# FFN sign weights stored as 8-bit floats, with their conversion moved to the Vector engine and a new scratch tile

A Trainium2 kernel in raw Bass, reviewed for correctness before it was run.

## The reference

~~~python
import numpy as np
import jax
import jax.numpy as jnp
def _softmax(x, axis=-1):
    return jax.nn.softmax(x, axis=axis)
def _gelu(x):
    return jax.nn.gelu(x, approximate=True)
def _silu(x):
    return jax.nn.silu(x)
def _sigmoid(x):
    return jax.nn.sigmoid(x)
def _layernorm(x, axis=-1, eps=1e-05):
    m = jnp.mean(x, axis=axis, keepdims=True)
    v = jnp.var(x, axis=axis, keepdims=True)
    return (x - m) / jnp.sqrt(v + eps)
def _scatter_add(tgt, idx, src, axis=0):
    return tgt.at[idx].add(src)
def _segment_sum(src, seg, n):
    return jax.ops.segment_sum(src, seg, n)
kernel_name = 'mk_prb_d1_jaxref_r4_ea4e85'
def setup_inputs(seed: int=0):
    np.random.seed(seed)
    _w = jnp.asarray
    def _L0_attn_setup():
        import jax, jax.numpy as jnp
        import numpy as np
        INFTY_APPROX = 1e+30
        ROTARY_BASE = 10000.0
        D_HEAD = 128
        def rope(x, base=ROTARY_BASE):
            *_, length, width = x.shape
            half = width // 2
            positions = jnp.arange(length)[:, None].astype(jnp.float32)
            ang_freqs = jnp.power(base, -jnp.arange(half) / half)[None, :]
            radians = positions * ang_freqs
            cos = jnp.cos(radians).astype(x.dtype)[None, None]
            sin = jnp.sin(radians).astype(x.dtype)[None, None]
            even, odd = jnp.split(x, 2, axis=-1)
            return jnp.concatenate([even * cos - odd * sin, even * sin + odd * cos], axis=-1)
        key = jax.random.key(seed)
        ks = jax.random.split(key, 5)
        B, T, M, H, D = (2, 512, 256, 8, D_HEAD)
        x = jax.random.normal(ks[0], (B, T, M), dtype=jnp.float32)
        scale = M ** (-0.5)
        wq = jax.random.normal(ks[1], (M, H, D), dtype=jnp.float32) * scale
        wk = jax.random.normal(ks[2], (M, H, D), dtype=jnp.float32) * scale
        wv = jax.random.normal(ks[3], (M, H, D), dtype=jnp.float32) * scale
        wo = jax.random.normal(ks[4], (H, D, M), dtype=jnp.float32) * scale
        return {'x': x, 'wq': wq, 'wk': wk, 'wv': wv, 'wo': wo}
    _L0_attn_in = _L0_attn_setup()
    def _L0_ffn_setup():
        import jax, jax.numpy as jnp
        import numpy as np
        import math
        D_IN = 256
        FEATURES = (1024, 1024, 256)
        BATCH, SEQ = (8, 512)
        def _conn_dense(kernel_bool, x):
            w = jnp.where(kernel_bool, jnp.float32(1.0), jnp.float32(-1.0))
            return x @ w
        key = jax.random.key(seed)
        kx, kk0, kk1, kk2 = jax.random.split(key, 4)
        x = jax.random.normal(kx, (BATCH, SEQ, D_IN), dtype=jnp.float32)
        k0 = jax.random.randint(kk0, (2 * D_IN, FEATURES[0]), 0, 2).astype(jnp.bool_)
        k1 = jax.random.randint(kk1, (FEATURES[0], FEATURES[1]), 0, 2).astype(jnp.bool_)
        k2 = jax.random.randint(kk2, (FEATURES[1], FEATURES[2]), 0, 2).astype(jnp.bool_)
        s0 = jnp.asarray(1.0 / math.sqrt(2 * D_IN), dtype=jnp.float32)
        s1 = jnp.asarray(1.0 / math.sqrt(FEATURES[0]), dtype=jnp.float32)
        s2 = jnp.asarray(1.0 / math.sqrt(FEATURES[1]), dtype=jnp.float32)
        return {'x': x, 'k0': k0, 'k1': k1, 'k2': k2, 's0': s0, 's1': s1, 's2': s2}
    _L0_ffn_in = _L0_ffn_setup()
    _d = {'L0_attn_x': _L0_attn_in['x'], 'L0_attn_wq': _L0_attn_in['wq'], 'L0_attn_wk': _L0_attn_in['wk'], 'L0_attn_wv': _L0_attn_in['wv'], 'L0_attn_wo': _L0_attn_in['wo'], 'L0_ffn_k0': _L0_ffn_in['k0'], 'L0_ffn_k1': _L0_ffn_in['k1'], 'L0_ffn_k2': _L0_ffn_in['k2'], 'L0_ffn_s0': _L0_ffn_in['s0'], 'L0_ffn_s1': _L0_ffn_in['s1'], 'L0_ffn_s2': _L0_ffn_in['s2']}
    _x0 = _d['L0_attn_x']
    _d['L0_attn_x'] = jax.random.normal(jax.random.fold_in(jax.random.key(seed), 1), (16, 512, 256), dtype=_x0.dtype)
    del _x0
    return _d
def reference(L0_attn_x, L0_attn_wq, L0_attn_wk, L0_attn_wv, L0_attn_wo, L0_ffn_k0, L0_ffn_k1, L0_ffn_k2, L0_ffn_s0, L0_ffn_s1, L0_ffn_s2):
    def _L0_attn_ref(x, wq, wk, wv, wo):
        import jax, jax.numpy as jnp
        import numpy as np
        INFTY_APPROX = 1e+30
        ROTARY_BASE = 10000.0
        D_HEAD = 128
        def rope(x, base=ROTARY_BASE):
            *_, length, width = x.shape
            half = width // 2
            positions = jnp.arange(length)[:, None].astype(jnp.float32)
            ang_freqs = jnp.power(base, -jnp.arange(half) / half)[None, :]
            radians = positions * ang_freqs
            cos = jnp.cos(radians).astype(x.dtype)[None, None]
            sin = jnp.sin(radians).astype(x.dtype)[None, None]
            even, odd = jnp.split(x, 2, axis=-1)
            return jnp.concatenate([even * cos - odd * sin, even * sin + odd * cos], axis=-1)
        B, T, M = x.shape
        q = jnp.einsum('bim,mhd->bhid', x, wq)
        k = jnp.einsum('bim,mhd->bhid', x, wk)
        v = jnp.einsum('bim,mhd->bhid', x, wv)
        q = rope(q)
        k = rope(k)
        s = jnp.einsum('bhid,bhjd->bhij', q, k) / jnp.asarray(D_HEAD, q.dtype)
        i = jnp.arange(T)[:, None]
        j = jnp.arange(T)[None, :]
        mask = (i < j)[None, None]
        s = s - jnp.asarray(INFTY_APPROX, s.dtype) * mask
        p = jax.nn.softmax(s, axis=-1)
        o = jnp.einsum('bhij,bhjd->bhid', p, v)
        return jnp.einsum('bhid,hdm->bim', o, wo)
    def _L0_ffn_ref(x, k0, k1, k2, s0, s1, s2):
        import jax, jax.numpy as jnp
        import numpy as np
        import math
        D_IN = 256
        FEATURES = (1024, 1024, 256)
        BATCH, SEQ = (8, 512)
        def _conn_dense(kernel_bool, x):
            w = jnp.where(kernel_bool, jnp.float32(1.0), jnp.float32(-1.0))
            return x @ w
        h = jnp.concatenate([x, -x], axis=-1)
        h = s0 * _conn_dense(k0, h)
        h = jax.nn.relu(h) * 2
        h = s1 * _conn_dense(k1, h)
        h = jax.nn.relu(h) * 2
        h = s2 * _conn_dense(k2, h)
        return h
    x = L0_attn_x
    xn = _layernorm(x, axis=-1)
    x = x + _L0_attn_ref(xn, L0_attn_wq, L0_attn_wk, L0_attn_wv, L0_attn_wo) + _L0_ffn_ref(xn, L0_ffn_k0, L0_ffn_k1, L0_ffn_k2, L0_ffn_s0, L0_ffn_s1, L0_ffn_s2)
    return x
_drawn_inputs = setup_inputs
def setup_inputs(seed=0):
    import zlib
    import numpy as np
    out = dict(_drawn_inputs(seed))
    spreads = {}
    factors = {'L0_attn_wq': 6.468, 'L0_attn_wk': 6.515}
    for name, (base, spread) in spreads.items():
        noise = np.random.default_rng([zlib.crc32(name.encode()), seed]).standard_normal(out[name].shape)
        drawn = base * np.exp(spread * noise) if base else spread * noise
        out[name] = jnp.asarray(drawn.astype(out[name].dtype))
    for name, factor in factors.items():
        out[name] = (out[name] * factor).astype(out[name].dtype)
    return out
~~~

## The kernel before

This version passed the check below.

~~~python
from contextlib import ExitStack
import concourse.bass as bass
from concourse import mybir
F32 = mybir.dt.float32
F16 = mybir.dt.float16
I32 = mybir.dt.int32
U8 = mybir.dt.uint8
ALU = mybir.AluOpType
ACT = mybir.ActivationFunctionType
AX = mybir.AxisListType
NB = 16
T = 512
M = 256
H = 8
G = NB * H
EPS = 1e-5
HI, LO = 0, 1
WIDTH = [128 * (i + 1) for i in range(4)]
S_OFF = {3: 0, 2: 512, 0: 896, 1: 1024}
S_FILLS = [(3,), (2, 0), (1,)]
SQUARE = {3: (0, 0, 4), 2: (0, 1, 4), 1: (1, 0, 2), 0: (1, 1, 2)}
SQ_AT = [0, 2048]
SQ_SIZE = [1024, 512]
PV_RUNS = [(0, 0, 2, 4), (1, 0, 2, 4), (2, 0, 2, 4), (3, 0, 3, 4), (0, 1, 0, 2), (1, 1, 1, 2)]
ORING = 10
TRING = 3
FIRST = 2
LAST = ((-1, range(0, 5)), (0, range(5, 7)), (1, range(7, 8)))
DELAY = dict(hi=0, lo=10, swap=2, straight=8, crossed=8, qhi=22, qhi_w=11, qlo=32, bias=0, exp=10, exp_i=0,
             inv=22, high=24, high_i=5, low=38, low_i=3, turned=42, x_hi=40, x_lo=50, x_turned=61)
class Queue:
    def __init__(self, sem):
        self.items, self.sem, self.count, self.seen = [], sem, 0, {}
    def wait(self, *events):
        for sem, value in events:
            if self.seen.get(id(sem), 0) < value:
                self.seen[id(sem)] = value
                self.items.append(lambda e, s=sem, v=value: e.wait_ge(s, v))
    def put(self, make, signal=True):
        if not signal:
            self.items.append(make)
            return None
        self.count += 1
        self.items.append(lambda e: make(e).then_inc(self.sem, 1))
        return (self.sem, self.count)
    def dma(self, make, sem, value):
        self.items.append(lambda e: make(e).then_inc(sem, 16))
        return (sem, value)
    def play(self, e):
        for item in self.items:
            item(e)
def block_kernel(nc, x, wq, wk, wv, wo, k0, k1, k2, s3, cosT, sinT, out):
    ctx = ExitStack()
    with ctx:
        def sb(name, shape, dt=F32):
            return ctx.enter_context(nc.sbuf_tensor(name, shape, dt))
        def sem(name):
            return ctx.enter_context(nc.semaphore(name))
        W = {n: sb("w" + n, [128, 2, 2048], F16) for n in "qkvo"}
        W0 = sb("w0", [128, 2, 1024], F16)
        W1 = sb("w1", [128, 8, 1024], F16)
        W2 = sb("w2", [128, 8, 256], F16)
        COS = sb("cos", [128, T])
        SIN = sb("sin", [128, T])
        MASK = sb("mask", [128, T])
        ID = sb("ident", [128, 128])
        X = sb("xnat", [128, 2, 4, M])
        XP = sb("xp", [128, 2, 4, M], F16)
        XT = sb("xT", [128, 2, 2, 4, 2, 128], F16)
        QK = sb("qk", [128, 2, 4, T], F16)
        TA = sb("ta", [128, TRING, T])
        TB = sb("tb", [128, TRING, T])
        V = sb("v", [128, 2, 4, 1024], F16)
        O = sb("o", [128, ORING, 2, T], F16)
        P = sb("p", [128, 2, 1280])
        PH = sb("ph", [128, 2, 3072], F16)
        PT = sb("pt", [128, 2, 24, 128], F16)
        H0 = sb("h0", [128, 2, 8, T], F16)
        H1 = sb("h1", [128, 2, 8, T], F16)
        BN = sb("bn", [128, 2, 4, 6])
        MV = sb("mv", [128, 2, 4, 2])
        VE = sb("ve", [128, 2, 4])
        RS = sb("rs", [128, 2, 4])
        HALF = sb("half", [128, 4])
        MX = sb("mx", [128, 4, 4])
        NM = sb("nm", [128, 4, 4])
        SM = sb("sm", [128, 4, 4])
        RI = sb("ri", [128, 4, 4])
        RK = sb("rk", [128, 4, 4])
        S3 = sb("s3", [128, 3])
        DG = sb("dg", [128, 4])
        AR = sb("ar", [128, 4])
        P2 = sb("p2", [128, 4])
        KN = sb("kn", [128, 4])
        SG = sb("sg", [128, 8])
        SC = sb("sc", [128, 8])
        AM = P[:, 1, 0:256].rearrange("p (i n) -> p i n", i=2)
        ONES = P[:, 1, 256:384]
        BANK = [ctx.enter_context(nc.psum_tensor(f"bank{i}", [128, 512], F32)) for i in range(8)]
        def xn(b):
            if b == 0:
                return XP[:].rearrange("p s t m -> p (s t m)").bitcast(F32).rearrange("p (t m) -> p t m", t=4)
            return XT[:, b % 2].rearrange("p s t c n -> p (s t c n)").bitcast(F32).rearrange("p (t m) -> p t m", t=4)
        stage = {
            "q": V[:, 0].rearrange("p a b -> p (a b)").bitcast(F32),
            "k": V[:, 1].rearrange("p a b -> p (a b)").bitcast(F32),
            "v": PH[:].rearrange("p r n -> p (r n)")[:, 0:4096].bitcast(F32),
            "o": O[:, 4:8].rearrange("p a b c -> p (a b c)").bitcast(F32),
        }
        stage3 = {n: v.rearrange("p (c n) -> p c n", c=1 if n == "o" else 2) for n, v in stage.items()}
        K1S = O[:, 0:4].rearrange("p a b c -> p (a b c)").bitcast(U8)
        K0S = O[:, 4:6].rearrange("p a b c -> p (a b c)").bitcast(U8)
        K2S = O[:, 8:9].rearrange("p a b c -> p (a b c)").bitcast(U8)
        pe, dve, act, pool = (Queue(sem("s_" + n)) for n in ("pe", "dve", "act", "pool"))
        sp = Queue(None)
        s_w = {n: sem("s_w" + n) for n in "qkvo"}
        s_k = [sem(f"s_k{i}") for i in range(3)]
        s_cos, s_sin, s_s3 = sem("s_cos"), sem("s_sin"), sem("s_s3")
        s_xt = sem("s_xt")
        s_x = [sem("s_x0"), sem("s_x1")]
        s_first = sem("s_first")
        s_pt = [sem("s_pt0"), sem("s_pt1")]
        s_out = [[sem(f"s_out{i}{f}") for f in range(2)] for i in range(2)]
        done = {}
        def x_load(b):
            if b >= 2:
                for f in range(2):
                    sp.wait(done["out", b - 2, f])
            src = x[b].rearrange("(t p) m -> p t m", p=128)
            done["x", b] = sp.dma(lambda e: e.dma_start(X[:, b % 2], src), s_x[b % 2], 16 * (b // 2 + 1))
        def w_load(n, src):
            done["w_in", n] = sp.dma(lambda e: e.dma_start(stage3[n] if n != "o" else stage[n].rearrange("p (h m) -> p h m", h=H), src),
                                     s_w[n], 16)
        def k_load(i, dst, src):
            done["k_in", i] = sp.dma(lambda e: e.dma_start(
                dst.bitcast(I32).rearrange("p (c n) -> p c n", c=src.shape[0] // 128),
                src.rearrange("(c p) n -> p c n", p=128)), s_k[i], 16)
        first = x[0].rearrange("(t p) m -> p t m", p=128)
        done["x_first"] = sp.dma(lambda e: e.dma_start(X[:, 0, 0:2], first[:, 0:2]), s_first, 16)
        done["x", 0] = sp.dma(lambda e: e.dma_start(X[:, 0, 2:4], first[:, 2:4]), s_x[0], 16)
        done["s3"] = sp.dma(lambda e: e.dma_start(S3[:], s3), s_s3, 16)
        k_load(0, K0S, k0)
        k_load(1, K1S, k1)
        w_load("q", wq.rearrange("(c p) h d -> p c (h d)", p=128))
        w_load("k", wk.rearrange("(c p) h d -> p c (h d)", p=128))
        done["cos"] = sp.dma(lambda e: e.dma_start(COS[:], cosT), s_cos, 16)
        done["sin"] = sp.dma(lambda e: e.dma_start(SIN[:], sinT), s_sin, 16)
        k_load(2, K2S, k2)
        w_load("v", wv.rearrange("(c p) h d -> p c (h d)", p=128))
        x_load(1)
        def last_load():
            sp.wait(done["k0_diff", 0], done["k0_diff", 1])
            w_load("o", wo.rearrange("h d m -> d h m"))
        c = pool.put(lambda e: e.memset(ID[:], 0.0))
        m = pool.put(lambda e: e.memset(MASK[:], 0.0))
        done["am_zero"] = pool.put(lambda e: e.memset(AM, 0.0))
        done["ones"] = pool.put(lambda e: e.memset(ONES, 1.0))
        done["half"] = pool.put(lambda e: e.memset(HALF[:], -0.5))
        pool.wait(c)
        done["ident"] = pool.put(lambda e: e.affine_select(
            out=ID[:], in_=ID[:], compare_op=ALU.not_equal, fill=1.0, base=0,
            pattern=[[-1, 128]], channel_multiplier=1))
        pool.wait(m)
        done["mask"] = pool.put(lambda e: e.affine_select(
            out=MASK[:, 384:512], in_=MASK[:, 384:512], compare_op=ALU.is_ge, fill=-1e30, base=0,
            pattern=[[-1, 128]], channel_multiplier=1))
        def pads():
            pool.wait(done["W", "v", 0], done["W", "v", 1])
            for r in range(2):
                for i in (2, 0):
                    for s in (HI, LO):
                        q, row, n = SQUARE[i]
                        a = SQ_AT[q] + s * SQ_SIZE[q] + row * n * 128 + WIDTH[i]
                        done["pad"] = pool.put(lambda e, r=r, a=a: e.memset(PH[:, r, a:a + 128], 0.0))
        def norm(b):
            r = b % 2
            if b == 0:
                dve.wait(done["x_first"])
            else:
                dve.wait(done["x", b])
            for t in range(4):
                if b == 0 and t == 2:
                    dve.wait(done["x", b])
                bn = dve.put(lambda e, t=t: e.bn_stats(BN[:, r, t, :], X[:, r, t, :]))
            dve.wait(bn)
            for t in range(4):
                mv = dve.put(lambda e, t=t: e.bn_aggr(MV[:, r, t, :], BN[:, r, t, :]))
            dve.wait(mv)
            ve = dve.put(lambda e: e.tensor_scalar(VE[:, r, :], MV[:, r, :, 1], EPS, 2.0 ** -12, ALU.add, ALU.mult))
            pool.wait(ve, done["half"])
            done["rstd", b] = pool.put(lambda e: e.tensor_tensor(RS[:, r, :], VE[:, r, :], HALF[:], ALU.pow))
        def norm_apply(b):
            r = b % 2
            dve.wait(done["rstd", b])
            if b >= 2:
                dve.wait(done["qk", 8 * b - 9, 1], done["v", b - 2, 1, 3], done["l0", b - 2, 7])
            for t in range(4):
                done["xn", b] = done["xn", b, t] = dve.put(lambda e, t=t: e.tensor_scalar(
                    xn(b)[:, t, :], X[:, r, t, :], MV[:, r, t, 0:1], RS[:, r, t:t + 1], ALU.subtract, ALU.mult))
        def largest(i, n):
            dve.wait(done["w_in", n], done["am_zero"])
            done["largest", i] = dve.put(lambda e: e.tensor_reduce(AM[:, i // 2, i % 2:i % 2 + 1], stage3[n], AX.XY, ALU.max,
                                                                   apply_absolute_value=True))
        def turn_largest(i):
            pe.wait(done["largest", i], done["largest", i + 1], done["am_zero"], done["ident"])
            f = Fill(("am", i))
            f.mm((0, 128), AM[:, i // 2], ID[:], True, True)
            f.end([("am_max", i)])
            dve.wait(done[f.key])
            done["am_max", i] = dve.put(lambda e: e.tensor_reduce(AR[:, i:i + 1], f.ps[:, 0:128], AX.X, ALU.max))
        def powers(i, least):
            dve.wait(done["am_max", i])
            a = dve.put(lambda e: e.tensor_scalar(AR[:, i:i + 1], AR[:, i:i + 1], least, None, ALU.max))
            dve.wait(a)
            a = dve.put(lambda e: e.tensor_scalar(AR[:, i + 1:i + 2].bitcast(I32), AR[:, i:i + 1].bitcast(I32),
                                                  0x7F800000, None, ALU.bitwise_and))
            dve.wait(a)
            a = dve.put(lambda e: e.tensor_scalar(DG[:, i:i + 2], ID[:, 0:2], AR[:, i + 1:i + 2], 2.0 ** -6,
                                                  ALU.mult, ALU.mult))
            pe.wait(a, done["ones"])
            f = Fill(("p2", i))
            f.mm((0, 2), ONES, DG[:, i:i + 2], True, True)
            f.end([("KN", i)])
            dve.wait(done[f.key])
            a = dve.put(lambda e: e.tensor_scalar(P2[:, i:i + 2], f.ps[:, 0:2], 1.0, None, ALU.mult))
            dve.wait(a)
            done["KN", i] = dve.put(lambda e: e.reciprocal(KN[:, i:i + 2], P2[:, i:i + 2]))
        def split_w(n, i, part, parts):
            c = 1 if n == "o" else 2
            w = 2048 // c // parts
            src = stage3[n][:, :, part * w:part * w + w]
            dst = [W[n][:, s, :].rearrange("p (c n) -> p c n", c=c)[:, :, part * w:part * w + w] for s in (HI, LO)]
            act.wait(done["KN", i - i % 2], done["w_in", n])
            hi = act.put(lambda e: e.activation(dst[HI], src, ACT.Copy, scale=KN[:, i:i + 1]))
            dve.wait(hi)
            done["W", n, part] = dve.put(lambda e: e.scalar_tensor_tensor(
                dst[LO], src, KN[:, i:i + 1], dst[HI], ALU.mult, ALU.subtract))
        def signs():
            dve.wait(done["s3"])
            a = dve.put(lambda e: e.tensor_scalar(SG[:, 0:3], S3[:], 0.0, None, ALU.is_ge))
            dve.wait(a)
            done["signs"] = dve.put(lambda e: e.tensor_scalar(SG[:, 0:3], SG[:, 0:3], 2.0, -1.0, ALU.mult, ALU.add))
        def ffn_scales():
            dve.wait(done["signs"])
            dve.put(lambda e: e.tensor_scalar(SG[:, 3:4], SG[:, 1:2], 2.0 ** -8, None, ALU.mult))
            dve.put(lambda e: e.tensor_scalar(SG[:, 4:5], SG[:, 1:2], -2.0 ** -9, None, ALU.mult))
            a = dve.put(lambda e: e.tensor_tensor(SC[:, 2:4], S3[:, 0:2], SG[:, 0:2], ALU.mult))
            done["k1_signs"] = a
            dve.wait(a)
            a = dve.put(lambda e: e.tensor_scalar(SC[:, 4:5], SC[:, 2:3], SC[:, 3:4], 64.0, ALU.mult, ALU.mult))
            dve.wait(a)
            done["ffn_scale"] = dve.put(lambda e: e.tensor_scalar(SC[:, 5:6], SC[:, 4:5], S3[:, 2:3], None, ALU.mult))
        def halves(v, half):
            return v.rearrange("p (c n) -> p c n", c=2)[:, :, half * 512:half * 512 + 512]
        def subtract_k0(half):
            dve.wait(done["k_in", 0])
            done["k0_diff", half] = dve.put(lambda e: e.tensor_tensor(
                W0[:, :, half * 512:half * 512 + 512], halves(K0S[:, 0:2048], half), halves(K0S[:, 2048:4096], half),
                ALU.subtract))
        def sign_k0(half):
            act.wait(done["k0_diff", half], done["signs"])
            w0 = W0[:, :, half * 512:half * 512 + 512]
            done["W0", half] = act.put(lambda e: e.activation(w0, w0, ACT.Copy, scale=SG[:, 0:1]))
        def convert_k1(q, first, last):
            q.wait(done["k1_signs"], done["k_in", 1])
            for n in range(first, last):
                src = K1S[:, n * 1024:(n + 1) * 1024]
                if q is pool:
                    done["W1", n] = q.put(lambda e, n=n, src=src: e.tensor_scalar(
                        W1[:, n, :], src, SG[:, 3:4], SG[:, 4:5], ALU.mult, ALU.add))
                else:
                    done["W1", n] = q.put(lambda e, n=n, src=src: e.activation(
                        W1[:, n, :], src, ACT.Identity, scale=SG[:, 3:4], bias=SG[:, 4:5]))
        def convert_k2():
            pool.wait(done["k_in", 2])
            done["W2"] = pool.put(lambda e: e.tensor_scalar(
                W2[:].rearrange("p c n -> p (c n)"), K2S[:, 0:2048], 2.0, -1.0, ALU.mult, ALU.add))
        fills = [0]
        users = [[] for _ in range(8)]
        clock = [0.0]
        later = []
        def at(delay, fn):
            later.append((clock[0] + delay, fn))
            later.sort(key=lambda item: item[0])
        def run_due():
            while later and later[0][0] <= clock[0]:
                later.pop(0)[1]()
        def need(key):
            while key not in done:
                later.pop(0)[1]()
            return done[key]
        class Fill:
            def __init__(self, key):
                self.bank = fills[0] % 8
                fills[0] += 1
                self.ps = BANK[self.bank]
                for k in users[self.bank]:
                    pe.wait(need(k))
                self.key, self.todo = key, []
            def mm(self, cols, lhsT, rhs, start, stop):
                self.todo.append(lambda e: e.matmul(self.ps[:, cols[0]:cols[1]], lhsT, rhs, start=start, stop=stop))
                clock[0] += max(cols[1] - cols[0], 128) / 512
            def turn(self, cols, src):
                self.todo.append(lambda e: e.transpose(self.ps[:, cols[0]:cols[1]], src, ID[:]))
                clock[0] += 0.4
            def wait(self, *events):
                self.todo.append(events)
            def begin(self, count=None):
                for make in self.todo[:count]:
                    if isinstance(make, tuple):
                        pe.wait(*make)
                    else:
                        pe.put(make, signal=False)
                self.todo = self.todo[count:] if count else []
            def end(self, read_by):
                self.begin(-1)
                done[self.key] = pe.put(self.todo[-1])
                users[self.bank] = read_by
            def group(self, cols, pairs):
                for n, (l, r) in enumerate(pairs):
                    self.mm(cols, l, r, n == 0, n == len(pairs) - 1)
        def split(f, hi_out, lo_out, hi_key, lo_key, scale=1.0, relu=False, free=(), cols=(0, 512)):
            src = f.ps[:, cols[0]:cols[1]]
            if len(hi_out.shape) == 3:
                src = src.rearrange("p (t n) -> p t n", n=hi_out.shape[2])
            def hi():
                act.wait(done[f.key], *[need(k) for k in free])
                func = ACT.Relu if relu else ACT.Copy
                done[hi_key] = act.put(lambda e: e.activation(hi_out, src, func, scale=scale))
            def lo():
                dve.wait(done[hi_key])
                if relu:
                    done[lo_key] = dve.put(lambda e: e.scalar_tensor_tensor(lo_out, src, 0.0, hi_out, ALU.max,
                                                                            ALU.subtract))
                else:
                    done[lo_key] = dve.put(lambda e: e.scalar_tensor_tensor(lo_out, src, scale, hi_out, ALU.mult,
                                                                            ALU.subtract))
            at(DELAY["hi"], hi)
            at(DELAY["lo"], lo)
        def three(a, b):
            return [(a(HI), b(HI)), (a(HI), b(LO)), (a(LO), b(HI))]
        def first_T():
            pe.wait(done["ident"])
            fs = [Fill(("T", c)) for c in range(2)]
            for t in range(4):
                pe.wait(done["xn", 0, t])
                for c, f in enumerate(fs):
                    f.turn((t * 128, t * 128 + 128), xn(0)[:, t, c * 128:c * 128 + 128])
                    if t < 3:
                        f.begin()
                    else:
                        f.end([("xT", 0, c)])
            for c, f in enumerate(fs):
                split(f, XT[:, 0, HI, :, c, :], XT[:, 0, LO, :, c, :], ("xT_hi", c), ("xT", 0, c))
        def norm_T(b):
            def hi():
                act.wait(done["xn", b])
                act.wait(done["xT", b - 1, 0] if b >= 2 else done["T", 1])
                done["xp", b, HI] = act.put(lambda e: e.activation(XP[:, HI], xn(b), ACT.Copy))
            def lo():
                dve.wait(done["xp", b, HI])
                done["xp", b, LO] = dve.put(lambda e: e.tensor_tensor(XP[:, LO], xn(b), XP[:, HI], ALU.subtract))
            def turned():
                sp.wait(done["xp", b, LO])
                done["xT", b, 0] = done["xT", b, 1] = sp.dma(lambda e: e.dma_start_transpose(
                    XT[:, b % 2].rearrange("p s t c n -> p (s t c) n"), XP[:].rearrange("p s t m -> p (s t m)")),
                    s_xt, 16 * b)
            at(DELAY["x_hi"], hi)
            at(DELAY["x_lo"], lo)
            at(DELAY["x_turned"], turned)
        def qk(g, w):
            b, h = divmod(g, H)
            n = 2 * g + w
            name = "qk"[w]
            pe.wait(need(("W", name, h // 2)), need(("xT", b, 0)), need(("xT", b, 1)))
            f = Fill(("qk", g, w))
            pairs = []
            for c in range(2):
                pairs += three(lambda s: W[name][:, s, c * 1024 + h * 128:c * 1024 + h * 128 + 128],
                               lambda s: XT[:, b % 2, s, :, c, :])
            f.group((0, 512), pairs)
            f.end([("rot_a", n)])
            r = n % TRING
            ta, tb = TA[:, r, :], TB[:, r, :]
            hi, lo = QK[:, g % 2, 2 * w, :], QK[:, g % 2, 2 * w + 1, :]
            def swap():
                act.wait(done[f.key])
                if n >= TRING:
                    act.wait(need(("rot", n - TRING)))
                act.put(lambda e: e.activation(TB[0:64, r, :], f.ps[64:128, :], ACT.Copy))
                done["swap", n] = act.put(lambda e: e.activation(TB[64:128, r, :], f.ps[0:64, :], ACT.Copy))
            def straight():
                dve.wait(done["swap", n], done["cos"])
                if n >= TRING:
                    dve.wait(need(("qk_hi", n - TRING)), need(("qk_lo", n - TRING)))
                done["rot_a", n] = dve.put(lambda e: e.tensor_tensor(ta, f.ps[:, :], COS[:], ALU.mult))
            def crossed():
                pool.wait(done["swap", n], done["sin"])
                a = pool.put(lambda e: e.tensor_tensor(tb, tb, SIN[:], ALU.mult))
                pool.wait(a, need(("rot_a", n)))
                done["rot", n] = pool.put(lambda e: e.tensor_tensor(ta, ta, tb, ALU.add))
            def hi_part():
                act.wait(need(("rot", n)))
                if g >= 2:
                    act.wait(need(("S", g - 2, 2)))
                done["qk_hi", n] = act.put(lambda e: e.activation(hi, ta, ACT.Copy))
            def lo_part():
                dve.wait(need(("qk_hi", n)))
                done["qk_lo", n] = dve.put(lambda e: e.tensor_tensor(lo, ta, hi, ALU.subtract))
            at(DELAY["swap"], swap)
            at(DELAY["straight"], straight)
            at(DELAY["crossed"] + 0.1, crossed)
            at(DELAY["qhi"] + DELAY["qhi_w"] * w, hi_part)
            at(DELAY["qlo"] + DELAY["qhi_w"] * w, lo_part)
        def scores(g):
            r = g % 2
            pe.wait(*[need(("qk_lo", 2 * g + w)) for w in range(2)])
            for u, tiles in enumerate(S_FILLS):
                f = Fill(("S", g, u))
                at_col = 0
                spans = []
                for i in tiles:
                    w = WIDTH[i]
                    f.group((at_col, at_col + w),
                            three(lambda s: QK[:, r, s, i * 128:i * 128 + 128], lambda s: QK[:, r, 2 + s, 0:w]))
                    spans.append((i, at_col))
                    at_col += w
                f.end([("max", g, tiles[-1])])
                def maxes(f=f, spans=spans):
                    dve.wait(done[f.key], done["mask"])
                    if g >= 2:
                        dve.wait(need(("P_lo", g - 2, 0)))
                    else:
                        dve.wait(need(("KN", 2)))
                    for i, a in spans:
                        w = WIDTH[i]
                        done["max", g, i] = dve.put(lambda e, i=i, a=a, w=w: e.tensor_tensor_reduce(
                            out=P[:, r, S_OFF[i]:S_OFF[i] + w], in0=f.ps[:, a:a + w], in1=MASK[:, 512 - w:512],
                            scale=1.0, scalar=-3.0e38, op0=ALU.add, op1=ALU.max,
                            accum_out=MX[:, g % 4, i:i + 1]))
                at(0, maxes)
            def bias():
                dve.wait(need(("max", g, 1)))
                done["bias", g] = dve.put(lambda e: e.tensor_scalar(NM[:, g % 4, :], MX[:, g % 4, :], SC[:, 1:2], None,
                                                                    ALU.mult))
            def exp_of(i):
                act.wait(need(("bias", g)))
                v = P[:, r, S_OFF[i]:S_OFF[i] + WIDTH[i]]
                done["exp", g, i] = act.put(lambda e: e.activation(
                    v, v, ACT.Exp, bias=NM[:, g % 4, i:i + 1], scale=SC[:, 0:1], accum_out=SM[:, g % 4, i:i + 1]))
            def inverse():
                dve.wait(need(("exp", g, 0)))
                done["inv", g] = dve.put(lambda e: e.reciprocal(RI[:, g % 4, :], SM[:, g % 4, :]))
                dve.wait(done["inv", g])
                done["inv_k", g] = dve.put(lambda e: e.tensor_scalar(RK[:, g % 4, :], RI[:, g % 4, :], 4096.0, None,
                                                                     ALU.mult))
            def high(i):
                pool.wait(need(("inv_k", g)))
                if g < 2:
                    pool.wait(done["W", "v", 0], done["W", "v", 1])
                if g >= 2:
                    pool.wait(need(("pt", g - 2)))
                v = P[:, r, S_OFF[i]:S_OFF[i] + WIDTH[i]]
                done["P_hi", g, i] = pool.put(lambda e: e.tensor_scalar(
                    part(r, i, HI), v, RI[:, g % 4, i:i + 1], 4096.0, ALU.mult, ALU.mult))
            def low(i):
                dve.wait(need(("P_hi", g, i)))
                v = P[:, r, S_OFF[i]:S_OFF[i] + WIDTH[i]]
                done["P_lo", g, i] = dve.put(lambda e: e.scalar_tensor_tensor(
                    part(r, i, LO), v, RK[:, g % 4, i:i + 1], part(r, i, HI), ALU.mult, ALU.subtract))
            def turned():
                sp.wait(need(("P_lo", g, 0)), done["pad"])
                if g >= 2:
                    sp.wait(need(("PV", g - 2)))
                for q in range(2):
                    a, n = SQ_AT[q], 2 * SQ_SIZE[q]
                    done["pt", g] = sp.dma(lambda e, a=a, n=n: e.dma_start_transpose(
                        PT[:, r, a // 128:(a + n) // 128, :], PH[:, r, a:a + n]), s_pt[r], 32 * (g // 2 + 1))
            at(DELAY["bias"], bias)
            at(DELAY["inv"], inverse)
            for n, i in enumerate((3, 2, 1, 0)):
                at(DELAY["exp"] + n * DELAY["exp_i"], lambda i=i: exp_of(i))
                at(DELAY["high"] + n * DELAY["high_i"], lambda i=i: high(i))
                at(DELAY["low"] + n * DELAY["low_i"], lambda i=i: low(i))
            at(DELAY["turned"], turned)
        def part(r, i, s):
            q, row, n = SQUARE[i]
            a = SQ_AT[q] + s * SQ_SIZE[q] + row * n * 128
            return PH[:, r, a:a + WIDTH[i]]
        def staged(s):
            if s < 4:
                return [("W1", k) for k in range(8)]
            return [("W", "o", p) for p in range(2)] if s < 8 else ["W2"]
        def values(g):
            b, h = divmod(g, H)
            r = g % 2
            pe.wait(need(("pt", g)))
            pe.wait(*[need(("vp", b, h // 4, t, LO)) for t in range(4)])
            f = Fill(("PV", g))
            for n, (j, q, i0, i1) in enumerate(PV_RUNS):
                keys = 4 if q == 0 else 2
                base = SQ_AT[q] // 128
                def turned(s):
                    at_ = [base + s * SQ_SIZE[q] // 128 + SQUARE[i][1] * keys + j for i in range(i0, i1)]
                    if len(at_) == 1:
                        return PT[:, r, at_[0], :]
                    return PT[:, r, at_[0]:(at_[1] - 1 if at_[1] else None):-keys, :]
                for m, (l, v) in enumerate(three(lambda s: V[:, s, j, h * 128:h * 128 + 128], turned)):
                    f.mm((128 * i0, 128 * i1), l, v, n == 0 and m == 0, n == 5 and m == 2)
            s = g % ORING
            f.end([("o", g, LO)])
            free = [("proj", (g - ORING) // H, 1)] if g >= ORING else staged(s)
            split(f, O[:, s, HI, :], O[:, s, LO, :], ("o", g, HI), ("o", g, LO), scale=2.0 ** -12, free=free)
        def v_proj(b, grp, t):
            pe.wait(need(("W", "v", grp)), need(("xT", b, 0)), need(("xT", b, 1)))
            f = Fill(("v", b, grp, t))
            pairs = []
            for c in range(2):
                pairs += three(lambda s: XT[:, b % 2, s, t, c, :],
                               lambda s: W["v"][:, s, c * 1024 + grp * 512:c * 1024 + grp * 512 + 512])
            f.group((0, 512), pairs)
            f.end([("vp", b, grp, t, LO)])
            free = [("PV", 8 * (b - 1) + 4 * grp + 3)] if b else [("W", n, p) for n in "qk" for p in range(4)]
            split(f, V[:, HI, t, grp * 512:grp * 512 + 512], V[:, LO, t, grp * 512:grp * 512 + 512],
                  ("vp", b, grp, t, HI), ("vp", b, grp, t, LO), scale=2.0 ** -6, free=free)
        def layer0(b, n):
            pe.wait(done["W0", n // 4])
            f = Fill(("l0", b, n))
            for c in range(2):
                f.wait(need(("xT", b, c)))
                for s in (HI, LO):
                    f.mm((0, 512), W0[:, c, n * 128:n * 128 + 128], XT[:, b % 2, s, :, c, :], c + s == 0, c + s == 2)
            f.end([("h0", b, n, LO)])
            free = [("l1", b - 1, 7)] if b else []
            split(f, H0[:, HI, n, :], H0[:, LO, n, :], ("h0", b, n, HI), ("h0", b, n, LO), relu=True, free=free)
        def layer1(b, n):
            f = Fill(("l1", b, n))
            for k in range(8):
                f.wait(done["W1", k], need(("h0", b, k, LO)))
                for s in (HI, LO):
                    f.mm((0, 512), W1[:, k, n * 128:n * 128 + 128], H0[:, s, k, :], k + s == 0, k + s == 8)
            f.end([("h1", b, n, LO)])
            free = [("l2", b - 1, 1)] if b else []
            split(f, H1[:, HI, n, :], H1[:, LO, n, :], ("h1", b, n, HI), ("h1", b, n, LO), relu=True, free=free)
        def layer2(b, u):
            pe.wait(done["W2"], *[need(("h1", b, k, LO)) for k in range(8)])
            f = Fill(("l2", b, u))
            for t in range(2):
                q = (2 * u + t) * 128
                f.group((256 * t, 256 * t + 256), [(H1[:, s, k, q:q + 128], W2[:, k, :]) for k in range(8)
                                                   for s in (HI, LO)])
            f.end([("ffn", b, u)])
            v = X[:, b % 2, 2 * u:2 * u + 2, :].rearrange("p t m -> p (t m)")
            def add():
                dve.wait(done[f.key], done["ffn_scale"])
                done["ffn", b, u] = dve.put(lambda e: e.scalar_tensor_tensor(v, f.ps[:, :], FS, v, ALU.mult, ALU.add))
            at(0, add)
        def proj_mm(f, b, q, cols, heads):
            for h in heads:
                s = (8 * b + h) % ORING
                f.wait(need(("o", 8 * b + h, LO)))
                for n, (l, r) in enumerate(three(lambda part: O[:, s, part, q * 128:q * 128 + 128],
                                                 lambda part: W["o"][:, part, h * 256:h * 256 + 256])):
                    f.mm(cols, l, r, h == 0 and n == 0, h == H - 1 and n == 2)
        def finish(f, b, q, width, key):
            n = width // 256
            v = X[:, b % 2, q:q + n, :].rearrange("p t m -> p (t m)")
            dve.wait(done[f.key], need(("ffn", b, q // 2)), done["attn_scale"])
            done[key] = dve.put(lambda e: e.scalar_tensor_tensor(v, f.ps[:, 0:width], AS, v, ALU.mult, ALU.add))
        def send(b, u):
            dst = out[b, 256 * u:256 * u + 256, :].rearrange("(t p) m -> p t m", p=128)
            done["out", b, u] = sp.dma(lambda e: e.dma_start(dst, X[:, b % 2, 2 * u:2 * u + 2, :]),
                                       s_out[b % 2][u], 16 * (b // 2 + 1))
        def proj(b, u):
            pe.wait(*[need(("W", "o", p)) for p in range(2)])
            f = Fill(("proj", b, u))
            for t in range(2):
                proj_mm(f, b, 2 * u + t, (256 * t, 256 * t + 256), range(H))
            f.end([("sum", b, u)])
            def add():
                finish(f, b, 2 * u, 512, ("sum", b, u))
                sp.wait(done["sum", b, u])
                send(b, u)
                if u == 1 and b + 2 < NB:
                    at(20, lambda: x_load(b + 2))
            at(0, add)
        last_fills = []
        def proj_last(heads):
            b = NB - 1
            if not last_fills:
                last_fills.extend(Fill(("proj", b, q)) for q in range(4))
            for q, f in enumerate(last_fills):
                proj_mm(f, b, q, (0, 256), heads)
                if heads[-1] < H - 1:
                    f.begin()
                    continue
                f.end([("sum", b, q)])
                finish(f, b, q, 256, ("sum", b, q))
                if q % 2:
                    sp.wait(done["sum", b, q])
                    send(b, q // 2)
        FS, AS = SC[:, 5:6], SC[:, 6:7]
        fillers = {}
        def add_filler(slot, order, job):
            fillers.setdefault(slot, []).append((order, job))
        for b in range(NB):
            z = 8 * b
            last = b == NB - 1
            if b:
                for n in range(8):
                    add_filler((z if b > 1 else 4) - 2 + n // 4, n % 4, lambda n=n, b=b: layer0(b, n))
                for t, (slot, order) in enumerate(((-2, 4), (0, 0), (0, 2), (0, 3))):
                    add_filler(z + slot, order, lambda b=b, t=t: v_proj(b, 0, t))
            else:
                for t in range(4):
                    add_filler(0, 4, lambda t=t: v_proj(0, 0, t))
            for n, slot in enumerate((0, 1, 2, 3, 4, 4, 5, 5)):
                if last:
                    slot = (0, 1, 2, 3, 4, 5, 5, 6)[n]
                elif b == 0:
                    if n < FIRST:
                        continue
                    slot = (-2, -2, -2, -2, -1, 0, 1, 1)[n]
                elif b == 1:
                    slot = (-3, -3, -2, -1, -1, 3, 4, 5)[n]
                add_filler(z + slot, 1 if n < 5 else 3, lambda b=b, n=n: layer1(b, n))
            for t, (slot, order) in enumerate(((3, 0), (3, 2), (3, 3), (4, 2))):
                add_filler(z + slot, order, lambda b=b, t=t: v_proj(b, 1, t))
            for k in range(2):
                add_filler(z + (7 if last else 6 + k if b else 2 + 2 * k), 5, lambda b=b, k=k: layer2(b, k))
                if not last:
                    add_filler(z + 9 + k, 2, lambda b=b, k=k: proj(b, k))
        for slot, heads in LAST:
            add_filler(G + slot, 4, lambda heads=heads: proj_last(heads))
        def normal(b):
            norm(b)
            at(20, lambda: norm_apply(b))
            norm_T(b)
        act.wait(done["half"])
        act.put(lambda e: e.activation(MV[:, 1, 0, 0:1], HALF[:, 0:1], ACT.Copy))
        norm(0)
        signs()
        ffn_scales()
        subtract_k0(0)
        sign_k0(0)
        norm_apply(0)
        subtract_k0(1)
        last_load()
        first_T()
        while later:
            later.pop(0)[1]()
        sign_k0(1)
        pool.wait(done["xn", 0])
        convert_k1(pool, 0, 5)
        convert_k1(act, 5, 8)
        largest(0, "q")
        largest(1, "k")
        for n in range(8):
            layer0(0, n)
            run_due()
        turn_largest(0)
        layer1(0, 0)
        run_due()
        powers(0, 2.0 ** -10)
        split_w("q", 0, 0, 4)
        split_w("k", 1, 0, 4)
        a = dve.put(lambda e: e.tensor_scalar(SC[:, 0:1], P2[:, 0:1], P2[:, 1:2], 2.0 ** -7, ALU.mult, ALU.mult))
        dve.wait(a)
        done["scale"] = dve.put(lambda e: e.tensor_scalar(SC[:, 1:2], SC[:, 0:1], -1.0, None, ALU.mult))
        layer1(0, 1)
        run_due()
        for g in range(-2, G + 2):
            jobs = [job for _, job in sorted(fillers.get(g, []), key=lambda item: item[0])]
            third = [jobs[k * len(jobs) // 3:(k + 1) * len(jobs) // 3] for k in range(3)]
            if g + 2 < G:
                for w in range(2):
                    qk(g + 2, w)
                    run_due()
                    if g == -1 and w == 0:
                        powers(2, 2.0 ** -30)
                        for p in range(2):
                            split_w("v", 2, p, 2)
                        pads()
            if g == -1:
                normal(1)
            if g == -2:
                convert_k2()
                at(3, lambda: largest(2, "v"))
                at(9, lambda: largest(3, "o"))
            if g == -1:
                split_w("q", 0, 1, 4)
                split_w("k", 1, 1, 4)
                for p in (2, 3):
                    at(3 + 12 * (p - 2), lambda p=p: split_w("q", 0, p, 4))
                    at(3 + 12 * (p - 2), lambda p=p: split_w("k", 1, p, 4))
            if g == 0:
                at(30, lambda: split_w("o", 3, 0, 2))
            if g == 2:
                split_w("o", 3, 1, 2)
                done["attn_scale"] = dve.put(lambda e: e.tensor_scalar(SC[:, 6:7], P2[:, 2:3], P2[:, 3:4], None,
                                                                       ALU.mult))
            for job in third[0]:
                job()
                run_due()
            if 0 <= g + 1 < G:
                scores(g + 1)
                run_due()
            for job in third[1]:
                job()
                run_due()
            if 0 <= g - 1 < G:
                values(g - 1)
                run_due()
            for job in third[2]:
                job()
                run_due()
            if g == -2:
                turn_largest(2)
            if g > 3 and g % 8 == 3 and g // 8 + 1 < NB:
                normal(g // 8 + 1)
        while later:
            later.pop(0)[1]()
        for b in (NB - 2, NB - 1):
            for u in range(2):
                sp.wait(done["out", b, u])
        block = ctx.enter_context(nc.Block())
        @block.sync
        def _(e):
            sp.play(e)
        @block.gpsimd
        def _(e):
            pool.play(e)
        @block.scalar
        def _(e):
            act.play(e)
        @block.vector
        def _(e):
            dve.play(e)
        @block.tensor
        def _(e):
            pe.play(e)
def kernel(L0_attn_x, L0_attn_wq, L0_attn_wk, L0_attn_wv, L0_attn_wo, L0_ffn_k0, L0_ffn_k1, L0_ffn_k2,
           L0_ffn_s0, L0_ffn_s1, L0_ffn_s2):
    import numpy as np
    import concourse.bacc as bacc
    from concourse.bass_utils import run_bass_kernel_spmd
    scales = [np.broadcast_to(np.asarray(s).reshape(1, 1), (128, 1)) for s in (L0_ffn_s0, L0_ffn_s1, L0_ffn_s2)]
    freqs = np.power(10000.0, -(np.arange(64, dtype=np.float32) / np.float32(64)).astype(np.float64))
    radians = freqs.astype(np.float32)[:, None] * np.arange(T, dtype=np.float32)[None, :]
    cos, sin = np.cos(radians.astype(np.float64)), np.sin(radians.astype(np.float64))
    arrays = {
        "x": L0_attn_x, "wq": L0_attn_wq, "wk": L0_attn_wk, "wv": L0_attn_wv, "wo": L0_attn_wo,
        "k0": np.ascontiguousarray(L0_ffn_k0).view(np.int32), "k1": np.ascontiguousarray(L0_ffn_k1).view(np.int32),
        "k2": np.ascontiguousarray(L0_ffn_k2).view(np.int32), "s3": np.concatenate(scales, axis=1),
        "cosT": (np.concatenate([cos, cos]).astype(np.float32) * np.float32(2.0 ** -6)),
        "sinT": (np.concatenate([-sin, sin]).astype(np.float32) * np.float32(2.0 ** -6)),
    }
    nc = bacc.Bacc("TRN2", target_bir_lowering=False, num_devices=1)
    maps, args = {}, []
    for name, a in arrays.items():
        a = np.ascontiguousarray(a)
        maps["in_" + name] = a
        args.append(nc.dram_tensor("in_" + name, a.shape, mybir.dt.from_np(a.dtype), kind="ExternalInput").ap())
    args.append(nc.dram_tensor("out_0", (NB, T, M), F32, kind="ExternalOutput").ap())
    block_kernel(nc, *args)
    r = run_bass_kernel_spmd(nc, [maps], core_ids=[0])
    return r.results[0]["out_0"]
~~~

## The change

The three FFN weight matrices hold only zeros or signs times a power of two, so the version stores W0, W1 and W2 in float8e5 instead of float16, which halves their SBUF footprint without losing a bit. Conversions that GpSimd performed for K1 and K2 go to VectorE, while ScalarE keeps its share of K1. Every instruction that writes an 8-bit tile passes `saturate=False`. A small tile `SS` takes 8-bit results computed from the converted W1 rows on GpSimd and ScalarE.

~~~diff
--- before.py
+++ after.py
@@ -4,8 +4,9 @@
 F32 = mybir.dt.float32
 F16 = mybir.dt.float16
 I32 = mybir.dt.int32
 U8 = mybir.dt.uint8
+F8 = mybir.dt.float8e5
 ALU = mybir.AluOpType
 ACT = mybir.ActivationFunctionType
 AX = mybir.AxisListType
 NB = 16
@@ -56,11 +57,12 @@
             return ctx.enter_context(nc.sbuf_tensor(name, shape, dt))
         def sem(name):
             return ctx.enter_context(nc.semaphore(name))
         W = {n: sb("w" + n, [128, 2, 2048], F16) for n in "qkvo"}
-        W0 = sb("w0", [128, 2, 1024], F16)
-        W1 = sb("w1", [128, 8, 1024], F16)
-        W2 = sb("w2", [128, 8, 256], F16)
+        W0 = sb("w0", [128, 2, 1024], F8)
+        W1 = sb("w1", [128, 8, 1024], F8)
+        SS = sb("ss", [128, 1024], F8)
+        W2 = sb("w2", [128, 8, 256], F8)
         COS = sb("cos", [128, T])
         SIN = sb("sin", [128, T])
         MASK = sb("mask", [128, T])
         ID = sb("ident", [128, 128])
@@ -255,27 +257,30 @@
         def subtract_k0(half):
             dve.wait(done["k_in", 0])
             done["k0_diff", half] = dve.put(lambda e: e.tensor_tensor(
                 W0[:, :, half * 512:half * 512 + 512], halves(K0S[:, 0:2048], half), halves(K0S[:, 2048:4096], half),
-                ALU.subtract))
+                ALU.subtract, saturate=False))
         def sign_k0(half):
             act.wait(done["k0_diff", half], done["signs"])
             w0 = W0[:, :, half * 512:half * 512 + 512]
-            done["W0", half] = act.put(lambda e: e.activation(w0, w0, ACT.Copy, scale=SG[:, 0:1]))
+            done["W0", half] = act.put(lambda e: e.activation(w0, w0, ACT.Copy, scale=SG[:, 0:1], saturate=False))
         def convert_k1(q, first, last):
             q.wait(done["k1_signs"], done["k_in", 1])
             for n in range(first, last):
                 src = K1S[:, n * 1024:(n + 1) * 1024]
-                if q is pool:
+                if q is dve:
                     done["W1", n] = q.put(lambda e, n=n, src=src: e.tensor_scalar(
-                        W1[:, n, :], src, SG[:, 3:4], SG[:, 4:5], ALU.mult, ALU.add))
+                        W1[:, n, :], src, SG[:, 3:4], SG[:, 4:5], ALU.mult, ALU.add, saturate=False))
                 else:
                     done["W1", n] = q.put(lambda e, n=n, src=src: e.activation(
-                        W1[:, n, :], src, ACT.Identity, scale=SG[:, 3:4], bias=SG[:, 4:5]))
+                        W1[:, n, :], src, ACT.Identity, scale=SG[:, 3:4], bias=SG[:, 4:5], saturate=False))
         def convert_k2():
-            pool.wait(done["k_in", 2])
-            done["W2"] = pool.put(lambda e: e.tensor_scalar(
-                W2[:].rearrange("p c n -> p (c n)"), K2S[:, 0:2048], 2.0, -1.0, ALU.mult, ALU.add))
+            dve.wait(done["k_in", 2])
+            done["W2"] = dve.put(lambda e: e.tensor_scalar(
+                W2[:].rearrange("p c n -> p (c n)"), K2S[:, 0:2048], 2.0, -1.0, ALU.mult, ALU.add, saturate=False))
+            pool.wait(done["W2"],*[done["W1",i] for i in range(8)])
+            a=pool.put(lambda e: e.tensor_tensor(SS[:],W1[:,0,:],W1[:,1,:],ALU.add,saturate=False))
+            a=act.put(lambda e: e.activation(SS[:],W1[:,0,:],ACT.Copy, saturate=False))
         fills = [0]
         users = [[] for _ in range(8)]
         clock = [0.0]
         later = []
@@ -650,9 +655,9 @@
         while later:
             later.pop(0)[1]()
         sign_k0(1)
         pool.wait(done["xn", 0])
-        convert_k1(pool, 0, 5)
+        convert_k1(dve, 0, 5)
         convert_k1(act, 5, 8)
         largest(0, "q")
         largest(1, "k")
         for n in range(8):
~~~

## The check

The check is the build for the chip, then a run in the instruction-level simulator with its race detector on. The run must end, and the outputs must be finite and agree with the reference within bounds. The ways it can end:

A. it passes
B. a data race: two accesses to the same memory (SBUF, PSUM or DRAM) that nothing orders, a PSUM bank conflict among them
C. a semaphore race: a wait that different increments can meet, or an increment or clear that is not ordered with a wait and can change what the wait sees
D. deadlock or hang: instructions wait on each other for ever, whether the build finds the cycle, the simulator stops, or the run times out
E. NaN or inf turns up in an output or on the way
F. wrong values: finite, but they differ from the reference by more than the check allows
G. a read of memory that was never written or still holds another tile's data, or an access out of bounds
H. the build refuses the kernel: no space, an operand or instruction that the hardware rules do not allow, or a check of the builder such as low-precision accumulation
I. the chip stops the program with an error

## The review, before the run

**Least trusted: `SS`.** `convert_k2` queues two writers of the same 1024 bytes per partition, on two engines:

`a=pool.put(lambda e: e.tensor_tensor(SS[:],W1[:,0,:],W1[:,1,:],ALU.add,saturate=False))`
`a=act.put(lambda e: e.activation(SS[:],W1[:,0,:],ACT.Copy, saturate=False))`

The first event is bound to `a` and then overwritten. No `act.wait(a)` stands between them.

Looking for an indirect order from GpSimd to ScalarE: ScalarE would have to wait, directly or through another engine, on a pool count at or past the GpSimd add. Every earlier `act.wait` was queued before that add existed, so each names a smaller pool count.

In the other direction, GpSimd waits for `done["W2"]` and the eight W1 events. W1 rows 5 to 7 are earlier ScalarE instructions. W2 is a VectorE instruction queued before the ScalarE copy, and VectorE had waited only on older ScalarE counts. Neither write is ordered with the other, and both cover all of `SS`. Nothing reads `SS`, so the output would not change, but a race detector still has an unordered write-write pair.

**ScalarE reading W1 row 0.** VectorE now writes this row and `convert_k2` adds no wait on ScalarE. ScalarE has already waited on `done["KN", 0]` in `split_w("q", 0, 0, 4)`. That VectorE count is later than all five `convert_k1(dve, 0, 5)` instructions, and each of them increments by one. Safe.

**GpSimd reading W1 rows 0 and 1.** Covered by `*[done["W1",i] for i in range(8)]`. Safe.

**W1 and W2 into the matmuls.** `layer1` uses `f.wait(done["W1", k], ...)` and `layer2` uses `pe.wait(done["W2"], ...)`. The events carry the new engine's semaphore, so the move follows through. Safe.

**Staging reuse in O.** K1S lies in slots 0–3 and K2S in slot 8. `staged(s)` returns all W1 events or W2, and `split` waits on them before writing O. Safe. K0S is still protected by `last_load` waiting on both `k0_diff` events.

**Scalars for convert_k1.** `k1_signs` is queued after the writes of `SG[:, 3:4]` and `SG[:, 4:5]` on VectorE, and VectorE waits on its own count. Safe.

**Deadlock.** VectorE now waits for `k_in` 1 and 2. Both DMAs are queued on SP before its first compute-dependent wait in `last_load`. GpSimd's new wait depends only on VectorE and ScalarE work that does not need later GpSimd work. No cycle.

**Space.** W0 goes from 4 to 2 KiB per partition, W1 from 16 to 8 and W2 from 4 to 2. `SS` adds 1 KiB, so the total falls.

**Numerics.** W0 holds −1, 0 or 1. W1 holds ±2^-9, from 2^-8·k − 2^-9. W2 holds ±1. e5m2 has normals down to 2^-14, so all are exact and `saturate` never matters. The unused sum in `SS` is 0 or ±2^-8, also exact. A zero s0 or s1 still gives sign +1.

**Legality.** Layers 0 and 1 feed an 8-bit stationary operand against float16 moving data, and layer 2 does the reverse. The Trainium skill's TensorE page states no rule against mixing these. The remaining doubt is whether the builder accepts `saturate=False` on tensor_tensor, tensor_scalar and activation, and 8-bit tensors on GpSimd. Moving the pool conversions to VectorE hints at some such limit. This is the second risk, since a refusal would come before any simulation.

**PSUM.** Bank rotation and its users are unchanged.

Chances: A 6%, B 62%, C 1%, D 2%, E 1%, F 3%, G 1%, H 23%, I 1%.

Forecast: B

## The result

The version failed with a data race.

~~~text
RaceCondition: Single-core race (core 0)
WRITE(ss) without proper synchronization with prior op WRITE(ss) which is Activation instruction #23, but this WRITE is only synchronized with Activation instructions through #20.
Prior Instruction I-2872 : ACT Activation out=[dt.float8e5@ss_set:[[1024, 128], [1, 1024]]] in=[dt.float8e5@w1_set:[[8192, 128], [1, 1024]], 0, 1, 0] func=ActivationFunctionType.Copy  update:S[s_act]++1
Current Instruction I-740 :  PL TensorTensor wait:S[s_act]>=8 out=[dt.float8e5@ss_set:[[1024, 128], [1, 1024]]] in=[dt.float8e5@w1_set:[[8192, 128], [1, 1024]], dt.float8e5@w1_set+1024:[[8192, 128], [1, 1024]]] op=AluOpType.add  update:S[s_pool]++1
~~~

## The repair

A later version passed the same check. Against the failing version:

~~~diff
--- before.py
+++ after.py
@@ -278,8 +278,8 @@
             done["W2"] = dve.put(lambda e: e.tensor_scalar(
                 W2[:].rearrange("p c n -> p (c n)"), K2S[:, 0:2048], 2.0, -1.0, ALU.mult, ALU.add, saturate=False))
             pool.wait(done["W2"],*[done["W1",i] for i in range(8)])
-            a=pool.put(lambda e: e.tensor_tensor(SS[:],W1[:,0,:],W1[:,1,:],ALU.add,saturate=False))
-            a=act.put(lambda e: e.activation(SS[:],W1[:,0,:],ACT.Copy, saturate=False))
+            a=pool.put(lambda e: e.tensor_tensor(SS[:,512:1024],W1[:,0,0:512],W1[:,1,0:512],ALU.add,saturate=False))
+            a=act.put(lambda e: e.activation(SS[:,0:512],W1[:,0,0:512],ACT.Copy, saturate=False))
         fills = [0]
         users = [[] for _ in range(8)]
         clock = [0.0]
~~~

## Why

**The fault.** `convert_k2` writes all of `SS` from two engines, one line after the other:

`a=pool.put(lambda e: e.tensor_tensor(SS[:],W1[:,0,:],W1[:,1,:],ALU.add,saturate=False))`
`a=act.put(lambda e: e.activation(SS[:],W1[:,0,:],ACT.Copy, saturate=False))`

Each covers 1024 one-byte elements in each of 128 partitions. The second line overwrites the first event in `a` without any queue waiting on it. Their order in the Python text orders nothing, because `pool` and `act` play on separate engines.

**The numbers in the message.** Counting `act.put` calls in code order:

- #1 is the copy into `MV`, and #2 is `sign_k0(0)`.
- #3 and #4 are the two high parts from `first_T`, and #5 is `sign_k0(1)`.
- #6 to #8 are `convert_k1(act, 5, 8)`.
- #9 to #16 are the high parts of `layer0(0, n)`, and #17 is that of `layer1(0, 0)`.
- #18 and #19 are the first `split_w` parts of "q" and "k".
- #20 is the high part of `layer1(0, 1)`.
- #21 and #22 are the two copies in the first `swap`, run in the pass g = -2 after the second `qk`.
- #23 is the copy into `SS`.

The last W1 row is #8, so GpSimd's direct wait is `S[s_act]>=8`, as printed.

GpSimd also waits for `done["W2"]`, a VectorE count. Let c be the clock after `layer1(0, 1)`. Its low part is due at c + 10. Two `qk` calls advance the clock by 6 each, so it is queued at c + 12, just before `convert_k2`, and contains a wait for #20. GpSimd therefore inherits order through #20. It has none against #23.

In the reverse direction, ScalarE's earlier waits name only older pool counts, directly or through other engines. In this run ScalarE's write was the prior one and the GpSimd add, I-740, was reported against it.

**The repair.** It has two effective lines. GpSimd now writes `SS[:,512:1024]`, and ScalarE writes `SS[:,0:512]`. The byte ranges are disjoint, so the two writes need no order. The shorter W1 slices only match the new shapes. Both engines still read `W1[:,0,0:512]`, and two reads do not conflict.

This is a cure for the race, because the shared bytes are gone. The two engines remain unordered. The passing run also shows that the detector accepts these two unordered writes to separate ranges of one SBUF tensor.

The repair leaves the float8e5 dtypes, the `saturate=False` arguments, the move of K1 and K2 conversion to VectorE, and the `pool.wait` line as they were. None of them caused the failure, and the repaired version passes with all of them.

Adding `act.wait(a)` between the two lines should also order the writes. ScalarE would wait for the GpSimd add, which needs ScalarE only through #20, and those are queued earlier. Not run.

**Not settled.** The failing run printed no output comparison. `SS` has no reader in the code, so the failure cannot be traced to any output value. What use `SS` was meant to have is not shown.

## On a chip

The contents of `SS` could depend on which engine wrote last, since the Trainium skill's page "Trainium Architecture — The Big Picture" says the engines run independently and calls unsynchronised access to the same memory a real hazard. No line reads `SS`, so by the code the kernel's output should not change; no chip run is shown.

## The review in hindsight

The review named the cause and chose B. The deciding step was "No `act.wait(a)` stands between them", followed by a search for an indirect order in both directions.

It also followed the one path that might have helped, GpSimd's wait on W2: "VectorE had waited only on older ScalarE counts". The tool confirms this with "only synchronized with Activation instructions through #20" against a write at #23. The review gave no instruction numbers there, though they could be counted from the code.

It also rightly kept the pair a race even though nothing reads `SS`. The 23% on a build refusal was open caution over `saturate=False` and 8-bit tensors on GpSimd. The failing version reached the race detector, and the repaired one passed with both.

## What to carry to other kernels

When a change adds a scratch tile, list its writers even if nothing reads it: two unordered writes from different engines to the same bytes fail the race check. For each pair of writers, look for a wait whose count is at or past the other write, following waits through third engines and counting the increments. An event that is returned and overwritten before any queue waits on it orders nothing by itself; a wait on a later count of the same engine's semaphore may still cover it. Where no order is needed, giving each engine its own byte range of an SBUF tile can remove the conflict, as it did in the repaired run. This does not carry over to PSUM: the Trainium skill's page "PSUM — Partial Sum Buffer" says that two engines in the same bank and 32-partition quadrant at once collide even at disjoint columns.
